# Raw-Bass two-layer graph kernel: an on-device test for adjacency entries other than 0 and 1, and a conditional general recomputation path on four engines

A Trainium2 kernel in raw Bass, reviewed for correctness before it was run.

## The reference

~~~python
import numpy as np
import jax
import jax.numpy as jnp
def _softmax(x, axis=-1):
    return jax.nn.softmax(x, axis=axis)
def _gelu(x):
    return jax.nn.gelu(x, approximate=True)
def _silu(x):
    return jax.nn.silu(x)
def _sigmoid(x):
    return jax.nn.sigmoid(x)
def _layernorm(x, axis=-1, eps=1e-05):
    m = jnp.mean(x, axis=axis, keepdims=True)
    v = jnp.var(x, axis=axis, keepdims=True)
    return (x - m) / jnp.sqrt(v + eps)
def _scatter_add(tgt, idx, src, axis=0):
    return tgt.at[idx].add(src)
def _segment_sum(src, seg, n):
    return jax.ops.segment_sum(src, seg, n)
kernel_name = 'mk_adj_resnorm_d2_adj_r2_de5e19'
def setup_inputs(seed: int=0):
    np.random.seed(seed)
    _w = jnp.asarray
    def _rec_inputs():
        import jax
        import jax.numpy as jnp
        _gk = jax.random.key(seed)
        x = -9.806e-05 + 1 * jax.random.normal(jax.random.fold_in(_gk, 1), (2048, 64), jnp.float32)
        _a = jax.random.bernoulli(jax.random.fold_in(_gk, 2), 0.000976562, (2048, 2048))
        _af = _a.astype(jnp.float32)
        adj = _af
        return (x, adj)
    x, adj = _rec_inputs()
    def _L0_gnn_setup():
        import jax, jax.numpy as jnp
        import numpy as np
        N, D_IN, D_OUT = (4096, 64, 64)
        MAX_NEIGH = 100
        DECAY = 0.5
        key = jax.random.key(seed)
        k1, k2, k3, k4 = jax.random.split(key, 4)
        stdv = 1.0 / np.sqrt(D_OUT)
        inputs = {'input': jax.random.normal(k1, (N, D_IN), dtype=jnp.float32), 'adj': jax.random.randint(k2, (N, N), 0, 2).astype(jnp.float32), 'weight': jax.random.uniform(k3, (D_IN, D_OUT), minval=-stdv, maxval=stdv, dtype=jnp.float32), 'bias': jax.random.uniform(k4, (D_OUT,), minval=-stdv, maxval=stdv, dtype=jnp.float32)}
        return inputs
    _L0_gnn_all = _L0_gnn_setup()
    _L0_gnn_in = {k: v for k, v in _L0_gnn_all.items() if k in ('weight', 'bias')}
    del _L0_gnn_all
    def _L1_gnn_setup():
        import jax, jax.numpy as jnp
        import numpy as np
        N, D_IN, D_OUT = (8192, 64, 64)
        AVG_DEG = 32.0
        L2_EPS = 1e-12
        key = jax.random.key(seed)
        kx, ka, kw, kb = jax.random.split(key, 4)
        X = jax.random.normal(kx, (N, D_IN), dtype=jnp.float32)
        adj = (jax.random.uniform(ka, (N, N)) < AVG_DEG / N).astype(jnp.float32)
        bound = 1.0 / np.sqrt(2 * D_IN)
        W = jax.random.uniform(kw, (2 * D_IN, D_OUT), dtype=jnp.float32, minval=-bound, maxval=bound)
        b = jax.random.uniform(kb, (D_OUT,), dtype=jnp.float32, minval=-bound, maxval=bound)
        return {'X': X, 'adj': adj, 'W': W, 'b': b}
    _L1_gnn_all = _L1_gnn_setup()
    _L1_gnn_in = {k: v for k, v in _L1_gnn_all.items() if k in ('W', 'b')}
    del _L1_gnn_all
    return {'x': x, 'adj': adj, 'L0_gnn_weight': _L0_gnn_in['weight'], 'L0_gnn_bias': _L0_gnn_in['bias'], 'L1_gnn_W': _L1_gnn_in['W'], 'L1_gnn_b': _L1_gnn_in['b']}
def reference(x, adj, L0_gnn_weight, L0_gnn_bias, L1_gnn_W, L1_gnn_b):
    import jax
    import jax.numpy as jnp
    def _L0_gnn_ref(input, adj, weight, bias):
        import jax, jax.numpy as jnp
        import numpy as np
        N, D_IN, D_OUT = (4096, 64, 64)
        MAX_NEIGH = 100
        DECAY = 0.5
        support = input @ weight
        mask = (adj != 0).astype(support.dtype)
        rank = jnp.cumsum(mask, axis=1)
        deg = rank[:, -1:]
        k = jnp.minimum(deg, float(MAX_NEIGH))
        pos = rank - (deg - k)
        w = mask * jnp.where(pos > 0, DECAY ** (k - pos), 0.0)
        out = w @ support + bias
        return out
    def _L1_gnn_ref(X, adj, W, b):
        import jax, jax.numpy as jnp
        import numpy as np
        N, D_IN, D_OUT = (8192, 64, 64)
        AVG_DEG = 32.0
        L2_EPS = 1e-12
        deg = jnp.clip(jnp.sum(adj, axis=1, keepdims=True) + 1.0, 1.0, None)
        h_neigh = (adj @ X + X) / deg
        concat = jnp.concatenate([X, h_neigh], axis=1)
        z = concat @ W + b
        out = jax.nn.relu(z)
        norm = jnp.linalg.norm(out, axis=1, keepdims=True)
        return out / jnp.maximum(norm, L2_EPS)
    x = _layernorm(x + _L0_gnn_ref(x, adj, L0_gnn_weight, L0_gnn_bias), axis=-1)
    x = _layernorm(x + _L1_gnn_ref(x, adj, L1_gnn_W, L1_gnn_b), axis=-1)
    return x
_drawn_inputs = setup_inputs
def setup_inputs(seed=0):
    import zlib
    import numpy as np
    out = dict(_drawn_inputs(seed))
    spreads = {}
    factors = {'L1_gnn_b': 3.942}
    for name, (base, spread) in spreads.items():
        noise = np.random.default_rng([zlib.crc32(name.encode()), seed]).standard_normal(out[name].shape)
        drawn = base * np.exp(spread * noise) if base else spread * noise
        out[name] = jnp.asarray(drawn.astype(out[name].dtype))
    for name, factor in factors.items():
        out[name] = (out[name] * factor).astype(out[name].dtype)
    return out
~~~

## The kernel before

This version passed the check below.

~~~python
from contextlib import ExitStack
import concourse.bass as bass
from concourse import mybir
P = 128
N, D = 2048, 64
NB = N // P
PARTS = 3
PD = PARTS * D
CH = 512
RT = CH // P
PAIRS = N // (2 * CH)
QB = 4
UNITS = 2 * NB // QB
RING = 8
WRING = 4
LAG = 3
PT = 2 * RT
SECOND = NB
FINISH = SECOND + LAG + 1
TS = 256
NEIGH = 100
EXP1 = 128
LN_EPS = 1e-5
SS_MIN = 1e-24
SUP_SCALE = 2.0 ** (127 - NEIGH)
LAYER1 = [(0, 0), (0, 1), (1, 0), (0, 2), (0, 3), (1, 1), (0, 4), (1, 2), (0, 5), (1, 3), (1, 4), (1, 5)]
LAST = 1
ALU = mybir.AluOpType
ACT = mybir.ActivationFunctionType
AX_X = mybir.AxisListType.X
F32 = mybir.dt.float32
BF16 = mybir.dt.bfloat16
I16 = mybir.dt.int16
def build(nc, x, adj, w0, b0, w1, b1, out):
    with ExitStack() as ctx:
        def sb(name, shape, dt):
            return ctx.enter_context(nc.sbuf_tensor(name, shape, dt))
        def psum(name, shape, dt):
            return ctx.enter_context(nc.psum_tensor(name, shape, dt))
        def sem(name):
            return ctx.enter_context(nc.semaphore(name))
        stage = sb("stage", [P, RING, RT, QB * P], F32)
        adjT = sb("adjT", [P, NB, N], BF16)
        wts = sb("wts", [P, 2, WRING, CH], BF16)
        xs = sb("xs", [P, NB, D], F32)
        xb = sb("xb", [P, NB, D], F32)
        xT = sb("xT", [P, NB // 2, P], F32)
        sup32 = sb("sup32", [P, NB, D], F32)
        left32 = sb("left32", [P, NB, D], F32)
        sup = sb("sup", [P, NB, PD], BF16)
        x1 = sb("x1", [P, NB, D], F32)
        x1T = sb("x1T", [P, PT // 2, P], F32)
        yu = sb("yu", [P, NB, 2, D], F32)
        ysp = sb("ysp", [P, NB, PD + 2], BF16)
        suffix = sb("suffix", [P, P], BF16)
        rest = sb("rest", [P, P], BF16)
        ident16 = sb("ident16", [P, P], BF16)
        ident32 = sb("ident32", [P, P], F32)
        wd0 = sb("wd0", [P, 2, D], F32)
        wd1 = sb("wd1", [P, 2, 2, D], F32)
        b0row = sb("b0row", [P, D], F32)
        b1row = sb("b1row", [P, D], F32)
        t0 = sb("t0", [P, 2 * PT, D], F32)
        t1 = sb("t1", [P, 2 * PT, D], F32)
        t2 = sb("t2", [P, 2 * PT, D], F32)
        var = sb("var", [P, 2, 2 * PT], F32)
        root = sb("root", [P, 2, 2 * PT], F32)
        small = sb("small", [P, 4, 2 * PT], F32)
        outs = sb("outs", [P, NB, D], F32)
        acc = psum("acc", [P, PT, TS], F32)
        tmp = psum("tmp", [P, 2, CH], F32)
        cnt = psum("cnt", [P, 2, CH], F32)
        agg = [cnt[:, :, :].rearrange("p b (h n) -> p (b h) n", h=2), acc[:, 0:RT, :], acc[:, RT:PT, :],
               tmp[:, :, :].rearrange("p b (h n) -> p (b h) n", h=2)]
        x_loaded = [sem(f"x_loaded{h}") for h in range(2)]
        w0_loaded = sem("w0_loaded")
        par_loaded = sem("par_loaded")
        adj_loaded = [sem(f"adj_loaded{i}") for i in range(RING)]
        wd_zeroed = sem("wd_zeroed")
        zeroed = sem("zeroed")
        ident32_ready = sem("ident32_ready")
        consts = sem("consts")
        xT_done = sem("xT_done")
        xT_ready = sem("xT_ready")
        sup_done = sem("sup_done")
        sup_steps = sem("sup_steps")
        sup_left = sem("sup_left")
        biased = sem("biased")
        scaled = sem("scaled")
        added = sem("added")
        squared = sem("squared")
        normed = sem("normed")
        summed = sem("summed")
        centred = sem("centred")
        spreads = sem("spreads")
        sup_ready = sem("sup_ready")
        tmp_full = sem("tmp_full")
        tmp_read = sem("tmp_read")
        cnt_done = [sem(f"cnt_done{i}") for i in range(2)]
        w_ready = [sem(f"w_ready{i}") for i in range(2)]
        w_used = [sem(f"w_used{i}") for i in range(2)]
        acc_read = sem("acc_read")
        x1_ready = sem("x1_ready")
        y_ready = sem("y_ready")
        diag_ready = sem("diag_ready")
        agg_done = sem("agg_done")
        chain = sem("chain")
        to_root = sem("to_root")
        rooted = sem("rooted")
        out_ready = sem("out_ready")
        stored = sem("stored")
        groups = [(p, NB // 2 - 1 - k, c) for p in range(PAIRS) for k in range(NB // 2) for c in range(2)]
        fills = []
        for i, g in enumerate(groups):
            if i == FINISH + 5:
                fills += [("x1T", 0)]
            if i == FINISH + 6:
                fills += [("yu", 0, 0), ("yu", 0, 1)]
            fills.append(("adj", g))
        fills += [("x1T", 1), ("yu", 1, 0), ("yu", 1, 1)]
        number = {f: i for i, f in enumerate(fills)}
        def unit(p, bp, c):
            return p * UNITS + (NB // QB - 1 - bp // 2) * 2 + c
        def nth(p, b):
            return p * NB + NB - 1 - b
        x_v = x.rearrange("(t p) d -> p t d", p=P)
        out_v = out.rearrange("(t p) d -> p t d", p=P)
        adj_v = adj.rearrange("(c r p) (q n) -> c q p r n", r=RT, p=P, n=QB * P)
        block = ctx.enter_context(nc.Block())
        @block.sync
        def _(sp):
            for h in (1, 0):
                sp.dma_start(xs[:, h * PT:(h + 1) * PT, :], x_v[:, h * PT:(h + 1) * PT, :]).then_inc(x_loaded[h], 16)
            for p in range(PAIRS):
                for q in range(NB // QB):
                    for c in range(2):
                        u = p * UNITS + 2 * q + c
                        if u >= RING:
                            v = u - RING
                            old = (v // UNITS, 2 * (NB // QB - 1 - v % UNITS // 2), v % 2)
                            sp.wait_ge(tmp_full, number[("adj", old)] + 1)
                        sp.dma_start(stage[:, u % RING, :, :],
                                     adj_v[2 * p + c, NB // QB - 1 - q]).then_inc(adj_loaded[u % RING], 16)
            for g in range(2):
                sp.wait_ge(out_ready, g + 1)
                sp.dma_start(out_v[:, g * PT:(g + 1) * PT, :],
                             outs[:, g * PT:(g + 1) * PT, :]).then_inc(stored, 16)
            sp.wait_ge(stored, 32)
        @block.gpsimd
        def _(pool):
            nc.gpsimd.memset(ident32[:], 0.0).then_inc(zeroed, 1)
            nc.gpsimd.memset(ident16[:], 0.0).then_inc(zeroed, 1)
            nc.gpsimd.memset(suffix[:], -float(EXP1)).then_inc(zeroed, 1)
            nc.gpsimd.memset(rest[:], -float(EXP1)).then_inc(zeroed, 1)
            def select(t, op, fill, s=1):
                return nc.gpsimd.affine_select(out=t[:, :], in_=t[:, :], compare_op=op, fill=fill, base=0,
                                               pattern=[[-s, P]], channel_multiplier=s)
            pool.wait_ge(zeroed, 4)
            select(ident32, ALU.not_equal, 1.0).then_inc(ident32_ready, 1)
            select(ident16, ALU.not_equal, 1.0).then_inc(consts, 1)
            pool.wait_ge(consts, 1)
            select(suffix, ALU.is_ge, 0.0).then_inc(consts, 1)
            select(rest, ALU.is_ge, 0.0, -1).then_inc(consts, 1)
            pool.wait_ge(consts, 3)
            select(suffix, ALU.not_equal, float(EXP1 * NEIGH)).then_inc(consts, 1)
            select(rest, ALU.not_equal, -float(EXP1 * (NEIGH + 1))).then_inc(consts, 1)
            nc.gpsimd.memset(ysp[:, :, PD:PD + 2], 1.0).then_inc(consts, 1)
            for p in range(PAIRS):
                for c in range(2):
                    pool.wait_ge(cnt_done[c], (p + 1) * NB)
                for b in range(p * PT, (p + 1) * PT):
                    d = adjT[:, b, b * P:(b + 1) * P]
                    nc.gpsimd.tensor_tensor(d, d, ident16[:, :], ALU.add).then_inc(diag_ready, 1)
                pool.wait_ge(tmp_read, number[("yu", p, 1)] + 1)
                u = yu[:, p * PT:(p + 1) * PT, 1, :]
                nc.gpsimd.tensor_tensor(u, u, b1row[:, :].unsqueeze(1).to_broadcast([P, PT, D]),
                                        ALU.add).then_inc(biased, 1)
            pool.wait_ge(biased, PAIRS)
            for g, step in LAYER1:
                v = slice(PT * g, PT * g + PT)
                if step == 0:
                    pool.wait_ge(scaled, g + 1)
                    nc.gpsimd.tensor_tensor(t0[:, v, :], t0[:, v, :], yu[:, v, 1, :], ALU.add).then_inc(added, 1)
                if step == 2 and g < LAST:
                    pool.wait_ge(normed, g + 1)
                    nc.gpsimd.tensor_tensor(t0[:, v, :], t0[:, v, :], x1[:, v, :], ALU.add).then_inc(summed, 1)
        @block.scalar
        def _(act):
            act.wait_ge(wd_zeroed, 2)
            for h in range(2):
                act.dma_start(wd0[h * D:(h + 1) * D, h, :], w0).then_inc(w0_loaded, 16)
            act.dma_start(b0row[:, :], b0.partition_broadcast(P)).then_inc(par_loaded, 16)
            act.dma_start(b1row[:, :], b1.partition_broadcast(P)).then_inc(par_loaded, 16)
            for h in range(2):
                act.dma_start(wd1[h * D:(h + 1) * D, h, 0, :], w1[D:2 * D, :]).then_inc(par_loaded, 16)
                act.dma_start(wd1[h * D:(h + 1) * D, h, 1, :], w1[0:D, :]).then_inc(par_loaded, 16)
            for k, h in enumerate((1, 0)):
                act.wait_ge(xT_done, k + 1)
                nc.scalar.copy(xT[:, 4 * h:4 * h + 4, :],
                               acc[:, 2 * h:2 * h + 2, :].rearrange("p a (b n) -> p (a b) n", n=P)).then_inc(xT_ready, 1)
            for k, h in enumerate((1, 0)):
                v = slice(h * PT, (h + 1) * PT)
                act.wait_ge(sup_done, k + 1)
                nc.scalar.activation(sup32[:, v, :], acc[:, 4 + 2 * h:6 + 2 * h, :].rearrange("p a (b d) -> p (a b) d", d=D),
                                     ACT.Copy, scale=SUP_SCALE).then_inc(sup_steps, 1)
                act.wait_ge(sup_steps, 3 * k + 1)
                nc.scalar.copy(sup[:, v, 0:D], sup32[:, v, :]).then_inc(sup_steps, 1)
                act.wait_ge(sup_left, k + 1)
                nc.scalar.copy(sup[:, v, D:2 * D], left32[:, v, :]).then_inc(sup_steps, 1)
            def take_root(n, k, v):
                act.wait_ge(to_root, n + 1)
                nc.scalar.activation(root[:, k, v], var[:, k, v], ACT.Sqrt).then_inc(rooted, 1)
            for p in range(PAIRS):
                for b in reversed(range(NB)):
                    for c in range(2):
                        n = nth(p, b)
                        act.wait_ge(cnt_done[c], n + 1)
                        if n >= WRING:
                            act.wait_ge(w_used[c], n - WRING + 1)
                        nc.scalar.activation(wts[:, c, b % WRING, :].bitcast(I16), cnt[:, c, :],
                                             ACT.Relu).then_inc(w_ready[c], 1)
                    if p == 1 and b == NB - 3 - LAG:
                        take_root(0, 0, slice(0, PT))
            take_root(1, 0, slice(0, PT))
            n = 2
            for g, step in LAYER1:
                v = slice(PT * g, PT * g + PT)
                if step == 0:
                    act.wait_ge(added, g + 1)
                    nc.scalar.activation(t1[:, v, :], t0[:, v, :], ACT.Relu).then_inc(squared, 1)
                    act.wait_ge(squared, 2 * g + 1)
                    nc.scalar.activation(t2[:, v, :], t1[:, v, :], ACT.Square).then_inc(squared, 1)
                if step == 1 or step == 4:
                    take_root(n, 1 if step == 1 else 0, v)
                    n += 1
                if step == 3:
                    act.wait_ge(centred, g + 1)
                    nc.scalar.activation(t1[:, v, :], t2[:, v, :], ACT.Square).then_inc(spreads, 1)
        @block.vector
        def _(dve):
            steps = [0]
            def link(ins):
                steps[0] += 1
                ins.then_inc(chain, 1)
                dve.wait_ge(chain, steps[0])
            roots = [0]
            def tmp_bank(f):
                n = number[f]
                dve.wait_ge(tmp_full, n + 1)
                return tmp[:, n % 2, :]
            def spread(v):
                return v.unsqueeze(2).to_broadcast([P, v.shape[1], D])
            def inverse_root(k, v):
                roots[0] += 1
                dve.wait_ge(rooted, roots[0])
                y, h = small[:, 2, v], small[:, 3, v]
                link(nc.vector.reciprocal(y, root[:, k, v]))
                link(nc.vector.tensor_tensor(h, y, y, ALU.mult))
                link(nc.vector.scalar_tensor_tensor(out=h, in0=h, scalar=-0.5, in1=var[:, k, v],
                                                    op0=ALU.mult, op1=ALU.mult))
                link(nc.vector.scalar_tensor_tensor(out=h, in0=h, scalar=1.5, in1=y, op0=ALU.add, op1=ALU.mult))
                return spread(h)
            def center(v):
                link(nc.vector.reduce_sum(small[:, 0, v], t0[:, v, :], AX_X))
                link(nc.vector.scalar_tensor_tensor(out=t2[:, v, :], in0=spread(small[:, 0, v]), scalar=-1.0 / D,
                                                    in1=t0[:, v, :], op0=ALU.mult, op1=ALU.add))
            def variance(k, v):
                link(nc.vector.tensor_tensor(t1[:, v, :], t2[:, v, :], t2[:, v, :], ALU.mult))
                link(nc.vector.reduce_sum(small[:, 1, v], t1[:, v, :], AX_X))
                nc.vector.tensor_scalar(var[:, k, v], small[:, 1, v], 1.0 / D, LN_EPS,
                                        ALU.mult, ALU.add).then_inc(to_root, 1)
            def finish_layer0(p, step):
                v, w = slice(0, PT), slice(p * PT, (p + 1) * PT)
                if step == 0:
                    for c in range(2):
                        dve.wait_ge(w_used[c], (p + 1) * NB)
                        sums = acc[:, c * RT:(c + 1) * RT, 0:PD].rearrange("p t (k d) -> p t d k", k=PARTS)
                        nc.vector.reduce_sum(t0[:, c * RT:(c + 1) * RT, :], sums, AX_X).then_inc(acc_read, 1)
                if step == 1:
                    dve.wait_ge(acc_read, 2 * p + 2)
                    link(nc.vector.tensor_tensor(t0[:, v, :], t0[:, v, :], xb[:, w, :], ALU.add))
                    center(v)
                if step == 2:
                    variance(0, v)
                if step == 4:
                    r = inverse_root(0, v)
                    nc.vector.tensor_tensor(x1[:, w, :], t2[:, v, :], r, ALU.mult).then_inc(x1_ready, 1)
                if step == 5:
                    bank = tmp_bank(("x1T", p))
                    nc.vector.tensor_copy(x1T[:, :, :], bank.rearrange("p (k n) -> p k n", k=4)).then_inc(tmp_read, 1)
                if step == 6:
                    for h in range(2):
                        bank = tmp_bank(("yu", p, h))
                        t = p * PT + h * RT
                        nc.vector.tensor_copy(yu[:, t:t + RT, :, :],
                                              bank.rearrange("p (t s d) -> p t s d", t=RT, s=2)).then_inc(tmp_read, 1)
                    dve.wait_ge(tmp_read, number[("yu", p, 1)] + 1)
                if step == 7:
                    link(nc.vector.tensor_copy(ysp[:, w, 0:D], yu[:, w, 0, :]))
                    link(nc.vector.tensor_tensor(t0[:, v, :], yu[:, w, 0, :], ysp[:, w, 0:D], ALU.subtract))
                    link(nc.vector.tensor_copy(ysp[:, w, D:2 * D], t0[:, v, :]))
                    nc.vector.tensor_tensor(ysp[:, w, 2 * D:3 * D], t0[:, v, :], ysp[:, w, D:2 * D],
                                            ALU.subtract).then_inc(y_ready, 1)
            nc.vector.memset(wd0[:], 0.0).then_inc(wd_zeroed, 1)
            nc.vector.memset(wd1[:], 0.0).then_inc(wd_zeroed, 1)
            for i, g in enumerate(groups):
                p, bp, c = g
                if i in (1, 3):
                    k = i // 2
                    v = slice((1 - k) * PT, (2 - k) * PT)
                    dve.wait_ge(sup_steps, 3 * k + 2)
                    nc.vector.tensor_tensor(left32[:, v, :], sup32[:, v, :], sup[:, v, 0:D],
                                            ALU.subtract).then_inc(sup_left, 1)
                    dve.wait_ge(sup_steps, 3 * k + 3)
                    nc.vector.tensor_tensor(sup[:, v, 2 * D:3 * D], left32[:, v, :], sup[:, v, D:2 * D],
                                            ALU.subtract).then_inc(sup_ready, 1)
                if i == 6:
                    dve.wait_ge(par_loaded, 16 * 6)
                    dve.wait_ge(x_loaded[0], 16)
                    dve.wait_ge(x_loaded[1], 16)
                    link(nc.vector.tensor_tensor(xb[:, :, :], xs[:, :, :],
                                                 b0row[:, :].unsqueeze(1).to_broadcast([P, NB, D]), ALU.add))
                if i >= FINISH:
                    finish_layer0(0, i - FINISH)
                bank = tmp_bank(("adj", g))
                i0 = (2 * p + c) * CH
                nc.vector.tensor_copy(adjT[:, 2 * bp:2 * bp + 2, i0:i0 + CH],
                                      bank.bitcast(BF16).rearrange("p (k n) -> p k n", k=2)).then_inc(tmp_read, 1)
            for step in range(8):
                finish_layer0(1, step)
            def layer1(g, step):
                v = slice(PT * g, PT * g + PT)
                a, b, c = t0[:, v, :], t1[:, v, :], t2[:, v, :]
                if step == 0:
                    for q in (2 * g, 2 * g + 1):
                        u = slice(RT * q, RT * q + RT)
                        dve.wait_ge(agg_done, q + 1)
                        nc.vector.tensor_scalar(small[:, 2, u], agg[q][:, :, PD], 1.0, None,
                                                ALU.max).then_inc(chain, 1)
                        nc.vector.reduce_sum(t0[:, u, :], agg[q][:, :, 0:PD].rearrange("p t (k d) -> p t d k", k=PARTS),
                                             AX_X).then_inc(chain, 1)
                    steps[0] += 4
                    dve.wait_ge(chain, steps[0])
                    link(nc.vector.reciprocal(small[:, 3, v], small[:, 2, v]))
                    nc.vector.tensor_tensor(a, a, spread(small[:, 3, v]), ALU.mult).then_inc(scaled, 1)
                if step == 1:
                    dve.wait_ge(squared, 2 * g + 2)
                    link(nc.vector.reduce_sum(small[:, 0, v], c, AX_X))
                    nc.vector.tensor_scalar(var[:, 1, v], small[:, 0, v], SS_MIN, None, ALU.max).then_inc(to_root, 1)
                if step == 2:
                    r = inverse_root(1, v)
                    nc.vector.tensor_tensor(a, b, r, ALU.mult).then_inc(normed, 1)
                if step == 3:
                    if g == LAST:
                        dve.wait_ge(normed, g + 1)
                        link(nc.vector.tensor_tensor(a, a, x1[:, v, :], ALU.add))
                    else:
                        dve.wait_ge(summed, g + 1)
                    link(nc.vector.reduce_sum(small[:, 0, v], a, AX_X))
                    nc.vector.scalar_tensor_tensor(out=c, in0=spread(small[:, 0, v]), scalar=-1.0 / D, in1=a,
                                                   op0=ALU.mult, op1=ALU.add).then_inc(centred, 1)
                if step == 4:
                    dve.wait_ge(spreads, g + 1)
                    link(nc.vector.reduce_sum(small[:, 1, v], b, AX_X))
                    nc.vector.tensor_scalar(var[:, 0, v], small[:, 1, v], 1.0 / D, LN_EPS,
                                            ALU.mult, ALU.add).then_inc(to_root, 1)
                if step == 5:
                    dve.wait_ge(centred, g + 1)
                    r = inverse_root(0, v)
                    nc.vector.tensor_tensor(outs[:, v, :], c, r, ALU.mult).then_inc(out_ready, 1)
            for g, step in LAYER1:
                layer1(g, step)
        @block.tensor
        def _(pe):
            def tmp_bank(f):
                n = number[f]
                if n >= 2:
                    pe.wait_ge(tmp_read, n - 1)
                return tmp[:, n % 2, :]
            def transpose_adj(i):
                p, bp, c = groups[i]
                u = unit(p, bp, c)
                pe.wait_ge(adj_loaded[u % RING], 16 * (u // RING + 1))
                bank = tmp_bank(("adj", groups[i])).bitcast(BF16)
                halves = stage[:, u % RING, :, :].bitcast(BF16)
                for k in range(2):
                    for r in range(RT):
                        j0 = ((2 * bp + k) % QB) * P
                        last = nc.tensor.transpose(bank[:, k * CH + r * P:k * CH + (r + 1) * P],
                                                   halves[:, r, 2 * j0 + 1:2 * (j0 + P):2], ident16[:, :])
                last.then_inc(tmp_full, 1)
            def count(p, b, c):
                n = nth(p, b)
                i0 = (2 * p + c) * CH
                if n >= 1:
                    pe.wait_ge(w_ready[c], n)
                pe.wait_ge(tmp_read, number[("adj", (p, b // 2, c))] + 1)
                if b < NB - 1:
                    nc.tensor.matmul(cnt[:, c, :], rest[:, :], adjT[:, b + 1, i0:i0 + CH], start=False, stop=False,
                                     skip_group_check=True)
                nc.tensor.matmul(cnt[:, c, :], suffix[:, :], adjT[:, b, i0:i0 + CH], start=(b == NB - 1), stop=True,
                                 skip_group_check=True).then_inc(cnt_done[c], 1)
            def weigh(p, b, c):
                n = nth(p, b)
                pe.wait_ge(w_ready[c], n + 1)
                if p == 0 and b in (NB - 1, PT - 1):
                    pe.wait_ge(sup_ready, 1 if b >= PT else 2)
                if b == NB - 1 and p > 0:
                    pe.wait_ge(acc_read, 2 * (p - 1) + c + 1)
                for r in range(RT):
                    last = nc.tensor.matmul(acc[:, c * RT + r, 0:PD], wts[:, c, b % WRING, r * P:(r + 1) * P],
                                            sup[:, b, :], start=(b == NB - 1 and r % 2 == 0), stop=(b == 0),
                                            skip_group_check=True)
                last.then_inc(w_used[c], 1)
            def transpose_x1(p):
                pe.wait_ge(x1_ready, p + 1)
                bank = tmp_bank(("x1T", p))
                for k in range(4):
                    t = p * PT + 2 * k
                    last = nc.tensor.transpose(bank[:, k * P:(k + 1) * P],
                                               x1[:, t:t + 2, :].rearrange("p t d -> p (t d)"), ident32[:, :])
                last.then_inc(tmp_full, 1)
            def multiply_x1(p):
                pe.wait_ge(par_loaded, 16 * 6)
                pe.wait_ge(tmp_read, number[("x1T", p)] + 1)
                for h in range(2):
                    bank = tmp_bank(("yu", p, h))
                    for k in range(2):
                        last = nc.tensor.matmul(bank[:, k * TS:(k + 1) * TS], x1T[:, 2 * h + k, :],
                                                wd1[:, :, :, :].rearrange("p t s d -> p (t s d)"),
                                                start=True, stop=True)
                    last.then_inc(tmp_full, 1)
            def aggregate(g, half):
                for r in range(RT):
                    t = g * RT + r
                    for b in range(half * PT, half * PT + PT):
                        last = nc.tensor.matmul(agg[g][:, r, 0:PD + 1], adjT[:, b, t * P:(t + 1) * P],
                                                ysp[:, b, 0:PD + 1], start=(b == 0 and r % 2 == 0),
                                                stop=(b == NB - 1), skip_group_check=True)
                if half == 1:
                    last.then_inc(agg_done, 1)
            pe.wait_ge(ident32_ready, 1)
            for n, h in enumerate((1, 0)):
                pe.wait_ge(x_loaded[h], 16)
                for k in range(4):
                    t = h * PT + 2 * k
                    last = nc.tensor.transpose(acc[:, 2 * h + k // 2, (k % 2) * P:(k % 2 + 1) * P],
                                               xs[:, t:t + 2, :].rearrange("p t d -> p (t d)"), ident32[:, :])
                last.then_inc(xT_done, 1)
            pe.wait_ge(consts, 1)
            transpose_adj(0)
            pe.wait_ge(w0_loaded, 32)
            for n, h in enumerate((1, 0)):
                pe.wait_ge(xT_ready, n + 1)
                for k in range(4):
                    last = nc.tensor.matmul(acc[:, 4 + 2 * h + k // 2, (k % 2) * P:(k % 2 + 1) * P],
                                            xT[:, 4 * h + k, :], wd0[:, :, :].rearrange("p t d -> p (t d)"),
                                            start=True, stop=True)
                last.then_inc(sup_done, 1)
            transpose_adj(1)
            pe.wait_ge(consts, 6)
            blocks = [(p, b) for p in range(PAIRS) for b in reversed(range(NB))]
            for n, (p, b) in enumerate(blocks):
                for c in range(2):
                    count(p, b, c)
                    if n >= LAG:
                        weigh(*blocks[n - LAG], c)
                    if c == 0 and n + 2 < len(groups):
                        if n + 2 == FINISH + 5:
                            transpose_x1(0)
                        if n + 2 == FINISH + 6:
                            multiply_x1(0)
                        transpose_adj(n + 2)
            for n in range(len(blocks) - LAG, len(blocks)):
                weigh(*blocks[n], 0)
                weigh(*blocks[n], 1)
            pe.wait_ge(y_ready, 1)
            pe.wait_ge(diag_ready, PT)
            aggregate(0, 0)
            pe.wait_ge(acc_read, 2 * PAIRS)
            aggregate(1, 0)
            aggregate(2, 0)
            transpose_x1(1)
            multiply_x1(1)
            pe.wait_ge(tmp_read, len(fills))
            aggregate(3, 0)
            pe.wait_ge(y_ready, 2)
            pe.wait_ge(diag_ready, NB)
            for g in range(NB // RT):
                aggregate(g, 1)
_INS = ['x', 'adj', 'L0_gnn_weight', 'L0_gnn_bias', 'L1_gnn_W', 'L1_gnn_b']
_OUTS = [((N, D), 'float32')]
def kernel(**inputs):
    import numpy as _np
    import concourse.bacc as _bacc
    from concourse import mybir as _mybir
    from concourse.bass_utils import run_bass_kernel_spmd as _run
    nc = _bacc.Bacc("TRN2", target_bir_lowering=False, num_devices=1)
    arrays, args = {}, []
    for name in _INS:
        a = _np.ascontiguousarray(inputs[name])
        arrays[f"in_{name}_dram"] = a
        args.append(nc.dram_tensor(f"in_{name}_dram", a.shape, _mybir.dt.from_np(a.dtype), kind="ExternalInput").ap())
    for i, (shape, dtype) in enumerate(_OUTS):
        dt = _mybir.dt.from_np(_np.dtype(dtype))
        args.append(nc.dram_tensor(f"out_{i}_dram", shape, dt, kind="ExternalOutput").ap())
    build(nc, *args)
    r = _run(nc, [arrays], core_ids=[0])
    return r.results[0]["out_0_dram"]
~~~

## The change

The fast kernel reads only the upper half of each adjacency float and relies on entries being exactly 0 or 1. This version has VectorE test every staged adjacency block while it is still in SBUF, and reduces the findings to one integer through a tiny matmul. SyncE, ScalarE, VectorE and TensorE then load that integer and branch. If any entry is neither 0 nor 1, they recompute both layers row block by row block in fp32 with runtime loops, reusing the staging ring as scratch, and overwrite the output.

~~~diff
--- before.py
+++ after.py
@@ -21,8 +21,9 @@
 NEIGH = 100
 EXP1 = 128
 LN_EPS = 1e-5
 SS_MIN = 1e-24
+GENERAL_STEPS = (12, 20)
 SUP_SCALE = 2.0 ** (127 - NEIGH)
 LAYER1 = [(0, 0), (0, 1), (1, 0), (0, 2), (0, 3), (1, 1), (0, 4), (1, 2), (0, 5), (1, 3), (1, 4), (1, 5)]
 LAST = 1
 ALU = mybir.AluOpType
@@ -30,8 +31,9 @@
 AX_X = mybir.AxisListType.X
 F32 = mybir.dt.float32
 BF16 = mybir.dt.bfloat16
 I16 = mybir.dt.int16
+I32 = mybir.dt.int32
 def build(nc, x, adj, w0, b0, w1, b1, out):
     with ExitStack() as ctx:
         def sb(name, shape, dt):
             return ctx.enter_context(nc.sbuf_tensor(name, shape, dt))
@@ -66,8 +68,20 @@
         var = sb("var", [P, 2, 2 * PT], F32)
         root = sb("root", [P, 2, 2 * PT], F32)
         small = sb("small", [P, 4, 2 * PT], F32)
         outs = sb("outs", [P, NB, D], F32)
+        verdict = sb("verdict", [P, CH * 2], BF16)
+        odd = sb("odd", [P, SECOND * 2], F32)
+        odd_sum = sb("odd_sum", [P, 1], F32)
+        ones = sb("ones", [P, 1], F32)
+        weighted = sb("weighted", [P, 1], I32)
+        def over_stage(k):
+            return stage[:, k, :, :].rearrange("p r n -> p (r n)")
+        g_adj, g_keep, g_decay, g_wts, g_opT, g_least = (over_stage(k) for k in (0, 1, 2, 4, 5, 6))
+        g_ends = stage[:, 3, 0, 0:1]
+        g_decay1 = stage[:, 2:4, :, :].rearrange("p k r n -> p (k r n)")[:, 1:N + 1]
+        g_y = over_stage(7)[:, 0:NB * (D + 2)].rearrange("p (t n) -> p t n", t=NB)
+        g_sup = left32
         acc = psum("acc", [P, PT, TS], F32)
         tmp = psum("tmp", [P, 2, CH], F32)
         cnt = psum("cnt", [P, 2, CH], F32)
         agg = [cnt[:, :, :].rearrange("p b (h n) -> p (b h) n", h=2), acc[:, 0:RT, :], acc[:, RT:PT, :],
@@ -107,8 +121,24 @@
         chain = sem("chain")
         to_root = sem("to_root")
         rooted = sem("rooted")
         out_ready = sem("out_ready")
+        looked = sem("looked")
+        odd_ready = sem("odd_ready")
+        weighted_ready = sem("weighted_ready")
+        g_start = sem("g_start")
+        g_loaded = sem("g_loaded")
+        g_operand = sem("g_operand")
+        g_turned = sem("g_turned")
+        g_turned_read = sem("g_turned_read")
+        g_product = sem("g_product")
+        g_done = sem("g_done")
+        g_chain = sem("g_chain")
+        g_to_root = sem("g_to_root")
+        g_rooted = sem("g_rooted")
+        g_x1 = sem("g_x1")
+        g_y_done = sem("g_y_done")
+        g_stored = sem("g_stored")
         stored = sem("stored")
         groups = [(p, NB // 2 - 1 - k, c) for p in range(PAIRS) for k in range(NB // 2) for c in range(2)]
         fills = []
         for i, g in enumerate(groups):
@@ -117,8 +147,9 @@
             if i == FINISH + 6:
                 fills += [("yu", 0, 0), ("yu", 0, 1)]
             fills.append(("adj", g))
         fills += [("x1T", 1), ("yu", 1, 0), ("yu", 1, 1)]
+        fills += [("odd",)]
         number = {f: i for i, f in enumerate(fills)}
         def unit(p, bp, c):
             return p * UNITS + (NB // QB - 1 - bp // 2) * 2 + c
         def nth(p, b):
@@ -138,15 +169,29 @@
                         if u >= RING:
                             v = u - RING
                             old = (v // UNITS, 2 * (NB // QB - 1 - v % UNITS // 2), v % 2)
                             sp.wait_ge(tmp_full, number[("adj", old)] + 1)
+                            sp.wait_ge(looked, groups.index(old) + 1)
                         sp.dma_start(stage[:, u % RING, :, :],
                                      adj_v[2 * p + c, NB // QB - 1 - q]).then_inc(adj_loaded[u % RING], 16)
             for g in range(2):
                 sp.wait_ge(out_ready, g + 1)
                 sp.dma_start(out_v[:, g * PT:(g + 1) * PT, :],
                              outs[:, g * PT:(g + 1) * PT, :]).then_inc(stored, 16)
             sp.wait_ge(stored, 32)
+            sp.wait_ge(weighted_ready, 1)
+            with sp.If(sp.value_load(weighted[0:1, 0:1]) > 0):
+                sp.wait_ge(g_start, 1)
+                for layer in range(2):
+                    with sp.Fori(0, NB) as t:
+                        n = t + layer * NB
+                        with sp.If(n > 0):
+                            sp.wait_ge(g_done, n)
+                        sp.dma_start(g_adj, adj[bass.ds(t * P, P), :]).then_inc(g_loaded, 16)
+                        if layer == 1:
+                            sp.wait_ge(g_done, n + 1)
+                            sp.dma_start(out[bass.ds(t * P, P), :], outs[:, 0, :]).then_inc(g_stored, 16)
+                            sp.wait_ge(g_stored, t * 16 + 16)
         @block.gpsimd
         def _(pool):
             nc.gpsimd.memset(ident32[:], 0.0).then_inc(zeroed, 1)
             nc.gpsimd.memset(ident16[:], 0.0).then_inc(zeroed, 1)
@@ -235,8 +280,13 @@
                     n += 1
                 if step == 3:
                     act.wait_ge(centred, g + 1)
                     nc.scalar.activation(t1[:, v, :], t2[:, v, :], ACT.Square).then_inc(spreads, 1)
+            act.wait_ge(weighted_ready, 1)
+            with act.If(act.value_load(weighted[0:1, 0:1]) > 0):
+                with act.Fori(0, 3 * NB) as n:
+                    act.wait_ge(g_to_root, n + 1)
+                    nc.scalar.activation(root[:, 0, 0:1], var[:, 0, 0:1], ACT.Sqrt).then_inc(g_rooted, 1)
         @block.vector
         def _(dve):
             steps = [0]
             def link(ins):
@@ -300,8 +350,14 @@
                     link(nc.vector.tensor_tensor(t0[:, v, :], yu[:, w, 0, :], ysp[:, w, 0:D], ALU.subtract))
                     link(nc.vector.tensor_copy(ysp[:, w, D:2 * D], t0[:, v, :]))
                     nc.vector.tensor_tensor(ysp[:, w, 2 * D:3 * D], t0[:, v, :], ysp[:, w, D:2 * D],
                                             ALU.subtract).then_inc(y_ready, 1)
+            def look(i):
+                p, bp, c = groups[i]
+                a = stage[:, unit(p, bp, c) % RING, 2 * (1 - bp % 2):2 * (1 - bp % 2) + 2, :]
+                nc.vector.scalar_tensor_tensor(out=verdict[:, :].rearrange("p (r n) -> p r n", r=2), in0=a, scalar=1.0,
+                                               in1=a, op0=ALU.is_equal, op1=ALU.not_equal,
+                                               accum_out=odd[:, i:i + 1]).then_inc(looked, 1)
             nc.vector.memset(wd0[:], 0.0).then_inc(wd_zeroed, 1)
             nc.vector.memset(wd1[:], 0.0).then_inc(wd_zeroed, 1)
             for i, g in enumerate(groups):
                 p, bp, c = g
@@ -325,10 +381,18 @@
                 bank = tmp_bank(("adj", g))
                 i0 = (2 * p + c) * CH
                 nc.vector.tensor_copy(adjT[:, 2 * bp:2 * bp + 2, i0:i0 + CH],
                                       bank.bitcast(BF16).rearrange("p (k n) -> p k n", k=2)).then_inc(tmp_read, 1)
+                look(i)
+            nc.vector.memset(ones[:, :], 1.0).then_inc(odd_ready, 1)
+            dve.wait_ge(looked, len(groups))
+            nc.vector.reduce_sum(odd_sum[:, :], odd[:, :], AX_X).then_inc(odd_ready, 1)
             for step in range(8):
                 finish_layer0(1, step)
+            bank = tmp_bank(("odd",))
+            nc.vector.tensor_copy(weighted[0:1, :], bank[0:1, 0:1]).then_inc(tmp_read, 1)
+            dve.wait_ge(tmp_read, len(fills))
+            nc.vector.sem_inc(weighted_ready, 1)
             def layer1(g, step):
                 v = slice(PT * g, PT * g + PT)
                 a, b, c = t0[:, v, :], t1[:, v, :], t2[:, v, :]
                 if step == 0:
@@ -369,8 +433,91 @@
                     r = inverse_root(0, v)
                     nc.vector.tensor_tensor(outs[:, v, :], c, r, ALU.mult).then_inc(out_ready, 1)
             for g, step in LAYER1:
                 layer1(g, step)
+            def general(layer, t):
+                n, k = t + layer * NB, [0]
+                base = 2 + layer * (GENERAL_STEPS[0] * NB + 1)
+                def glink(ins):
+                    k[0] += 1
+                    ins.then_inc(g_chain, 1)
+                    dve.wait_ge(g_chain, t * GENERAL_STEPS[layer] + (base + k[0]))
+                def groot(m):
+                    dve.wait_ge(g_rooted, m + 1)
+                    y, h = small[:, 2, 0:1], small[:, 3, 0:1]
+                    glink(nc.vector.reciprocal(y, root[:, 0, 0:1]))
+                    glink(nc.vector.tensor_tensor(h, y, y, ALU.mult))
+                    glink(nc.vector.scalar_tensor_tensor(out=h, in0=h, scalar=-0.5, in1=var[:, 0, 0:1],
+                                                         op0=ALU.mult, op1=ALU.mult))
+                    glink(nc.vector.scalar_tensor_tensor(out=h, in0=h, scalar=1.5, in1=y, op0=ALU.add, op1=ALU.mult))
+                    return h
+                def gnorm(m, dst, done):
+                    glink(nc.vector.reduce_sum(small[:, 0, 0:1], a, AX_X))
+                    glink(nc.vector.scalar_tensor_tensor(out=c, in0=small[:, 0, 0:1].to_broadcast([P, D]),
+                                                         scalar=-1.0 / D, in1=a, op0=ALU.mult, op1=ALU.add))
+                    glink(nc.vector.tensor_tensor(b, c, c, ALU.mult))
+                    glink(nc.vector.reduce_sum(small[:, 1, 0:1], b, AX_X))
+                    nc.vector.tensor_scalar(var[:, 0, 0:1], small[:, 1, 0:1], 1.0 / D, LN_EPS,
+                                            ALU.mult, ALU.add).then_inc(g_to_root, 1)
+                    r = groot(m)
+                    nc.vector.tensor_scalar(dst, c, r, None, ALU.mult).then_inc(done, 1)
+                a, b, c = t0[:, 0, :], t1[:, 0, :], t2[:, 0, :]
+                dve.wait_ge(g_loaded, n * 16 + 16)
+                if layer == 0:
+                    glink(nc.vector.tensor_scalar(g_keep, g_adj, 0.0, 0.5, ALU.is_equal, ALU.max))
+                    glink(nc.vector.tensor_tensor_scan(g_decay[:, ::-1], g_keep[:, ::-1], g_least, 1.0,
+                                                       ALU.mult, ALU.max))
+                    nc.vector.tensor_tensor(g_wts, g_decay1, g_decay, ALU.subtract).then_inc(g_operand, 1)
+                else:
+                    nc.vector.tensor_copy(g_wts, g_adj).then_inc(g_operand, 1)
+                dve.wait_ge(g_turned, n + 1)
+                nc.vector.tensor_copy(g_opT, acc[:, :, :].rearrange("p t n -> p (t n)")).then_inc(g_turned_read, 1)
+                dve.wait_ge(g_product, n + 1)
+                if layer == 0:
+                    glink(nc.vector.tensor_tensor(a, tmp[:, 0, 0:D], xb[:, bass.ds(t, 1), :].rearrange("p t d -> p (t d)"),
+                                                  ALU.add))
+                    glink(nc.vector.tensor_copy(b, a))
+                    gnorm(t, x1[:, bass.ds(t, 1), :].rearrange("p t d -> p (t d)"), g_done)
+                else:
+                    y = g_y[:, bass.ds(t, 1), 0:D].rearrange("p t d -> p (t d)")
+                    u = yu[:, bass.ds(t, 1), 1, :].rearrange("p t d -> p (t d)")
+                    glink(nc.vector.tensor_scalar(small[:, 2, 0:1], tmp[:, 0, D:D + 1], 1.0, 1.0, ALU.add, ALU.max))
+                    glink(nc.vector.reciprocal(small[:, 3, 0:1], small[:, 2, 0:1]))
+                    glink(nc.vector.tensor_tensor(a, tmp[:, 0, 0:D], y, ALU.add))
+                    glink(nc.vector.scalar_tensor_tensor(out=a, in0=a, scalar=small[:, 3, 0:1], in1=u,
+                                                         op0=ALU.mult, op1=ALU.add))
+                    glink(nc.vector.tensor_scalar(a, a, 0.0, None, ALU.max))
+                    glink(nc.vector.tensor_tensor(b, a, a, ALU.mult))
+                    glink(nc.vector.reduce_sum(small[:, 0, 0:1], b, AX_X))
+                    nc.vector.tensor_scalar(var[:, 0, 0:1], small[:, 0, 0:1], SS_MIN, None, ALU.max).then_inc(g_to_root, 1)
+                    r = groot(t * 2 + NB)
+                    glink(nc.vector.scalar_tensor_tensor(out=a, in0=a, scalar=r,
+                                                         in1=x1[:, bass.ds(t, 1), :].rearrange("p t d -> p (t d)"),
+                                                         op0=ALU.mult, op1=ALU.add))
+                    gnorm(t * 2 + NB + 1, outs[:, 0, :], g_done)
+                assert k[0] == GENERAL_STEPS[layer], k[0]
+            dve.wait_ge(weighted_ready, 1)
+            with dve.If(dve.value_load(weighted[0:1, 0:1]) > 0):
+                dve.wait_ge(stored, 32)
+                nc.vector.memset(g_least, 2.0 ** -NEIGH).then_inc(g_chain, 1)
+                nc.vector.tensor_scalar(g_sup[:, :, :], sup32[:, :, :], 2.0 / SUP_SCALE, None, ALU.mult).then_inc(g_chain, 1)
+                nc.vector.memset(g_ends, 1.0).then_inc(g_start, 1)
+                dve.wait_ge(g_start, 1)
+                dve.wait_ge(g_chain, 2)
+                with dve.Fori(0, NB) as t:
+                    general(0, t)
+                dve.wait_ge(g_x1, 1)
+                nc.vector.tensor_copy(xT[:, :, :], acc[:, 0:RT, :].rearrange("p a (b n) -> p (a b) n", n=P)).then_inc(g_x1, 1)
+                dve.wait_ge(g_x1, 3)
+                yv = acc[:, :, :].rearrange("p k (t s d) -> p (k t) s d", t=2, s=2)
+                nc.vector.tensor_copy(g_y[:, :, 0:D], yv[:, :, 0, :]).then_inc(g_y_done, 1)
+                nc.vector.memset(g_y[:, :, D:D + 2], 1.0).then_inc(g_y_done, 1)
+                nc.vector.tensor_tensor(yu[:, :, 1, :], yv[:, :, 1, :],
+                                        b1row[:, :].unsqueeze(1).to_broadcast([P, NB, D]), ALU.add).then_inc(g_y_done, 1)
+                dve.wait_ge(g_y_done, 3)
+                nc.vector.memset(t1[:, 0, :], 0.0).then_inc(g_chain, 1)
+                with dve.Fori(0, NB) as t:
+                    general(1, t)
         @block.tensor
         def _(pe):
             def tmp_bank(f):
                 n = number[f]
@@ -429,8 +576,21 @@
                         last = nc.tensor.matmul(bank[:, k * TS:(k + 1) * TS], x1T[:, 2 * h + k, :],
                                                 wd1[:, :, :, :].rearrange("p t s d -> p (t s d)"),
                                                 start=True, stop=True)
                     last.then_inc(tmp_full, 1)
+            def general(layer, t):
+                n = t + layer * NB
+                pe.wait_ge(g_operand, n + 1)
+                for b in range(NB):
+                    last = nc.tensor.transpose(acc[:, b // 2, (b % 2) * P:(b % 2 + 1) * P],
+                                               g_wts[:, b * P:(b + 1) * P], ident32[:, :])
+                last.then_inc(g_turned, 1)
+                pe.wait_ge(g_turned_read, n + 1)
+                for b in range(NB):
+                    right, w = (g_sup, D) if layer == 0 else (g_y, D + 1)
+                    last = nc.tensor.matmul(tmp[:, 0, 0:w], g_opT[:, b * P:(b + 1) * P], right[:, b, 0:w],
+                                            start=(b == 0), stop=(b == NB - 1))
+                last.then_inc(g_product, 1)
             def aggregate(g, half):
                 for r in range(RT):
                     t = g * RT + r
                     for b in range(half * PT, half * PT + PT):
@@ -481,14 +641,35 @@
             aggregate(1, 0)
             aggregate(2, 0)
             transpose_x1(1)
             multiply_x1(1)
+            pe.wait_ge(odd_ready, 2)
+            nc.tensor.matmul(tmp_bank(("odd",))[0:1, 0:1], odd_sum[:, :], ones[:, :], start=True,
+                             stop=True).then_inc(tmp_full, 1)
             pe.wait_ge(tmp_read, len(fills))
             aggregate(3, 0)
             pe.wait_ge(y_ready, 2)
             pe.wait_ge(diag_ready, NB)
             for g in range(NB // RT):
                 aggregate(g, 1)
+            pe.wait_ge(weighted_ready, 1)
+            with pe.If(pe.value_load(weighted[0:1, 0:1]) > 0):
+                pe.wait_ge(g_start, 1)
+                with pe.Fori(0, NB) as t:
+                    general(0, t)
+                pe.wait_ge(g_done, NB)
+                for k in range(NB // 2):
+                    last = nc.tensor.transpose(acc[:, k // 2, (k % 2) * P:(k % 2 + 1) * P],
+                                               x1[:, 2 * k:2 * k + 2, :].rearrange("p t d -> p (t d)"), ident32[:, :])
+                last.then_inc(g_x1, 1)
+                pe.wait_ge(g_x1, 2)
+                for k in range(NB // 2):
+                    last = nc.tensor.matmul(acc[:, k, :], xT[:, k, :], wd1[:, :, :, :].rearrange("p t s d -> p (t s d)"),
+                                            start=True, stop=True)
+                last.then_inc(g_x1, 1)
+                pe.wait_ge(g_y_done, 3)
+                with pe.Fori(0, NB) as t:
+                    general(1, t)
 _INS = ['x', 'adj', 'L0_gnn_weight', 'L0_gnn_bias', 'L1_gnn_W', 'L1_gnn_b']
 _OUTS = [((N, D), 'float32')]
 def kernel(**inputs):
     import numpy as _np
~~~

## The check

The check is the build for the chip, then a run in the instruction-level simulator with its race detector on. The run must end, and the outputs must be finite and agree with the reference within bounds. The ways it can end:

A. it passes
B. a data race: two accesses to the same memory (SBUF, PSUM or DRAM) that nothing orders, a PSUM bank conflict among them
C. a semaphore race: a wait that different increments can meet, or an increment or clear that is not ordered with a wait and can change what the wait sees
D. deadlock or hang: instructions wait on each other for ever, whether the build finds the cycle, the simulator stops, or the run times out
E. NaN or inf turns up in an output or on the way
F. wrong values: finite, but they differ from the reference by more than the check allows
G. a read of memory that was never written or still holds another tile's data, or an access out of bounds
H. the build refuses the kernel: no space, an operand or instruction that the hardware rules do not allow, or a check of the builder such as low-precision accumulation
I. the chip stops the program with an error

## The review, before the run

The reference draws `adj` from a Bernoulli and casts it, so every entry is 0 or 1. `look` computes `(a == 1.0) != a`, which is 0 for both values. Every column of `odd` is then 0, `weighted` is 0, and no `If` body runs. The general path must still build. The probe and the tail handshake do run.

**Stage ring.** `look(i)` reads `stage` after the copy of group i.
- DVE has then waited on `tmp_full` for that group. PE waited on `adj_loaded` before it, so the load is ordered transitively.
- For reuse, SP waits `looked >= groups.index(old) + 1`. For u = 8, v = 0 and old = (0, 6, 0), index 2, so the wait is for 3. Groups 0 and 2 are the two halves of that unit, and both looks lie within the first three.
- The last unit, u = 15, gives old = (0, 0, 1), index 15, and waits for 16.
- The `tmp_full` wait that covers PE's reads stays in place.
- The new wait adds no cycle: the 16 looks of pair 0 need only pair 0 loads.

**Probe coverage.** `2 * (1 - bp % 2)` picks rows 0:2 for odd `bp` and 2:4 for even `bp`, so each unit is covered once. There are 32 groups and `SECOND * 2` = 32 columns of `odd`. All are written, and `dve.wait_ge(looked, len(groups))` precedes the reduction.

**Scratch `verdict`, the place that deserves the least trust.** Every `look` overwrites it and nothing reads it. Between look(i) and look(i+1) the only wait is `tmp_full`, which reaches back two fills, so no semaphore orders the two writes. Both are VectorE instructions in one in-order queue, and this is write after write. The documented same-engine danger, in the Trainium skill's VectorE page, is a read of a result still in flight, and every read here is waited for. A detector that demands a semaphore for same-engine write after write would object.

**tmp fills.** There are 32 adj, 2 x1T, 4 yu and 1 odd, which makes 39.
- `("odd",)` is number 38, so it uses bank 0. PE waits `tmp_read >= 37`, meaning `("yu", 1, 0)`, the previous user of bank 0 (number 36), has been copied.
- DVE may still read bank 1, which is a different bank.
- DVE waits for `tmp_full` 39, copies, and raises `tmp_read` to 39. PE waits `len(fills)` = 39 before `aggregate(3, 0)` reuses both banks.
- The 1×1 matmul has `start=True`. The later aggregation starts again in each bank, so written bits are clean.

**Flag.** `odd_ready` gets 2 increments, both issued before `finish_layer0(1, ...)`, and PE waits for 2. This closes no cycle, because DVE reaches the odd copy after step 7 and PE's odd matmul needs only step 6. `weighted_ready` rises after `dve.wait_ge(tmp_read, len(fills))`, so the write to `weighted` is complete before any `value_load`. Only element [0:1, 0:1] is read, and it is written.

**Space.** The existing tensors take 206,656 bytes per partition. The additions are 2048 + 128 + 12, about 208,850 in total. That is below the about 208 KiB left after the DMA scratch. Sixteen new semaphores bring the kernel to 64.

**Building the dormant path.**
- `GENERAL_STEPS` holds: layer 0 has 2 + 2 + 4 + 4 = 12 links; layer 1 has 7 + 4 + 1 + 4 + 4 = 20. The assertion passes.
- Views fit: `g_decay1` takes 1:2049 of 4096, `g_y` takes 1056 of 2048, and `acc` holds 8 × 256 = 2048 columns, so sixteen transposes fill it.
- `yv` splits 256 into 2 × 2 × 64, matching the columns of `wd1`.
- Matmul outputs stay within one bank.
- Residual risk lies in runtime waits, the reversed scan view and `accum_out` with `not_equal`. The accumulator destination is fp32; only the discarded output is bf16.

**Numerics.** The fast path's arithmetic is unchanged, so agreement should match the earlier version.

Chances: A 71%, B 12%, C 2%, D 3%, E 1%, F 2%, G 1%, H 7%, I 1%.

Forecast: A

## The result

The version failed with a data race.

~~~text
RaceCondition: Single-core race (core 0)
WRITE(verdict) without proper synchronization with prior op WRITE(verdict) which is DVE instruction #8, but this WRITE is only synchronized with DVE instructions through #5.
Prior Instruction I-470 : DVE TensorScalarPtr out=[dt.bfloat16@verdict_set:[[1024, 128], [1, 1024]], dt.float32@odd_set+1:[[32, 128], [1, 1]]] in=[dt.float32@stage_set+2048:[[16384, 128], [1, 1024]], 1, dt.float32@stage_set+2048:[[16384, 128], [1, 1024]]] op0=AluOpType.is_equal reverse0=False op1=AluOpType.not_equal reverse1=False apply_transpose=False is_tensor_scalar_addr=False is_scalar_tensor_tensor=True is_tensor_tensor_scan=False negate_second_output=False  update:S[looked]++1
Current Instruction I-473 : DVE TensorScalarPtr out=[dt.bfloat16@verdict_set:[[1024, 128], [1, 1024]], dt.float32@odd_set+2:[[32, 128], [1, 1]]] in=[dt.float32@stage_set+1024:[[16384, 128], [1, 1024]], 1, dt.float32@stage_set+1024:[[16384, 128], [1, 1024]]] op0=AluOpType.is_equal reverse0=False op1=AluOpType.not_equal reverse1=False apply_transpose=False is_tensor_scalar_addr=False is_scalar_tensor_tensor=True is_tensor_tensor_scan=False negate_second_output=False  update:S[looked]++1
~~~

## The repair

A later version passed the same check. Against the failing version:

~~~diff
--- before.py
+++ after.py
@@ -184,13 +184,12 @@
                 for layer in range(2):
                     with sp.Fori(0, NB) as t:
                         n = t + layer * NB
-                        with sp.If(n > 0):
-                            sp.wait_ge(g_done, n)
+                        sp.wait_ge(g_done, n + 1)
                         sp.dma_start(g_adj, adj[bass.ds(t * P, P), :]).then_inc(g_loaded, 16)
                         if layer == 1:
-                            sp.wait_ge(g_done, n + 1)
+                            sp.wait_ge(g_done, n + 2)
                             sp.dma_start(out[bass.ds(t * P, P), :], outs[:, 0, :]).then_inc(g_stored, 16)
-                            sp.wait_ge(g_stored, t * 16 + 16)
+                sp.wait_ge(g_stored, 16 * NB)
         @block.gpsimd
         def _(pool):
             nc.gpsimd.memset(ident32[:], 0.0).then_inc(zeroed, 1)
@@ -352,6 +351,8 @@
                     nc.vector.tensor_tensor(ysp[:, w, 2 * D:3 * D], t0[:, v, :], ysp[:, w, D:2 * D],
                                             ALU.subtract).then_inc(y_ready, 1)
             def look(i):
+                if i > 0:
+                    dve.wait_ge(looked, i)
                 p, bp, c = groups[i]
                 a = stage[:, unit(p, bp, c) % RING, 2 * (1 - bp % 2):2 * (1 - bp % 2) + 2, :]
                 nc.vector.scalar_tensor_tensor(out=verdict[:, :].rearrange("p (r n) -> p r n", r=2), in0=a, scalar=1.0,
@@ -436,7 +437,7 @@
                 layer1(g, step)
             def general(layer, t):
                 n, k = t + layer * NB, [0]
-                base = 2 + layer * (GENERAL_STEPS[0] * NB + 1)
+                base = 1 + layer * GENERAL_STEPS[0] * NB
                 def glink(ins):
                     k[0] += 1
                     ins.then_inc(g_chain, 1)
@@ -459,6 +460,8 @@
                     nc.vector.tensor_scalar(var[:, 0, 0:1], small[:, 1, 0:1], 1.0 / D, LN_EPS,
                                             ALU.mult, ALU.add).then_inc(g_to_root, 1)
                     r = groot(m)
+                    if layer == 1:
+                        dve.wait_ge(g_stored, t * 16)
                     nc.vector.tensor_scalar(dst, c, r, None, ALU.mult).then_inc(done, 1)
                 a, b, c = t0[:, 0, :], t1[:, 0, :], t2[:, 0, :]
                 dve.wait_ge(g_loaded, n * 16 + 16)
@@ -498,11 +501,12 @@
             dve.wait_ge(weighted_ready, 1)
             with dve.If(dve.value_load(weighted[0:1, 0:1]) > 0):
                 dve.wait_ge(stored, 32)
-                nc.vector.memset(g_least, 2.0 ** -NEIGH).then_inc(g_chain, 1)
+                nc.vector.memset(g_least, 2.0 ** -NEIGH).then_inc(g_done, 1)
                 nc.vector.tensor_scalar(g_sup[:, :, :], sup32[:, :, :], 2.0 / SUP_SCALE, None, ALU.mult).then_inc(g_chain, 1)
                 nc.vector.memset(g_ends, 1.0).then_inc(g_start, 1)
                 dve.wait_ge(g_start, 1)
-                dve.wait_ge(g_chain, 2)
+                dve.wait_ge(g_done, 1)
+                dve.wait_ge(g_chain, 1)
                 with dve.Fori(0, NB) as t:
                     general(0, t)
                 dve.wait_ge(g_x1, 1)
@@ -514,7 +518,6 @@
                 nc.vector.tensor_tensor(yu[:, :, 1, :], yv[:, :, 1, :],
                                         b1row[:, :].unsqueeze(1).to_broadcast([P, NB, D]), ALU.add).then_inc(g_y_done, 1)
                 dve.wait_ge(g_y_done, 3)
-                nc.vector.memset(t1[:, 0, :], 0.0).then_inc(g_chain, 1)
                 with dve.Fori(0, NB) as t:
                     general(1, t)
         @block.tensor
@@ -656,7 +659,7 @@
                 pe.wait_ge(g_start, 1)
                 with pe.Fori(0, NB) as t:
                     general(0, t)
-                pe.wait_ge(g_done, NB)
+                pe.wait_ge(g_done, NB + 1)
                 for k in range(NB // 2):
                     last = nc.tensor.transpose(acc[:, k // 2, (k % 2) * P:(k % 2 + 1) * P],
                                                x1[:, 2 * k:2 * k + 2, :].rearrange("p t d -> p (t d)"), ident32[:, :])
~~~

## Which parts matter

Each of these was run through the same check:

- only the part of the repair at lines 187 to 193 (from `with sp.If(n > 0):`) of the failing version: failed with a data race, as before
- only the part of the repair at lines 355 to 355 (from `p, bp, c = groups[i]`) of the failing version: passed the check
- only the part of the repair at lines 439 to 462 (from `base = 2 + layer * (GENERAL_STEPS[0] * NB + 1)`) of the failing version: failed with a data race, as before
- only the part of the repair at lines 501 to 501 (from `nc.vector.memset(g_least, 2.0 ** -NEIGH).then_inc(g_chain, 1)`) of the failing version: failed with a data race, as before
- only the part of the repair at lines 505 to 505 (from `dve.wait_ge(g_chain, 2)`) of the failing version: failed with a data race, as before
- only the part of the repair at lines 517 to 659 (from `nc.vector.memset(t1[:, 0, :], 0.0).then_inc(g_chain, 1)`) of the failing version: failed with a data race, as before

## Why

**The fault.** Every `look(i)` writes the whole of one scratch tensor, `verdict`, declared once as `sb("verdict", [P, CH * 2], BF16)`. Its instruction ends in `.then_inc(looked, 1)`, but VectorE waits on `looked` only once, after the loop: `dve.wait_ge(looked, len(groups))`. Inside the loop, consecutive looks rewrite `verdict` with no wait made for that purpose.

**Counting to the message.** The tool's numbers match VectorE's program order, counted from 1 without the waits:

- #1 and #2 are the memsets of `wd0` and `wd1`.
- #3 is the `adjT` copy of i = 0, and #4 is `look(0)`.
- #5 and #6 are the two subtractions in `if i in (1, 3)` at i = 1.
- #7 is the `adjT` copy of i = 1, and #8 is `look(1)`.
- #9 is the copy of i = 2, and #10 is `look(2)`.

The prior instruction writes `odd_set+1` and the current one writes `odd_set+2`. They are therefore `look(1)`, #8, and `look(2)`.

**Why "through #5".** Two chains of waits bear on `look(2)`.

- For group 2, VectorE waits `tmp_full` to reach 3. Before that transpose PE waited `tmp_read` to reach 1, which is the copy #3.
- At i = 1, VectorE waited `sup_steps` to reach 3. ScalarE raised it to 3 only after `act.wait_ge(sup_left, k + 1)`, and `sup_left` comes from #5.

The best of these is #5, and `look(1)` is #8. The second chain also explains why the first pair is not reported: #5 lies after `look(0)`, #4, so `look(1)` is ordered behind it.

Where the fills of neighbouring groups follow each other directly, the `tmp_full` chain does not order their looks. It reaches back to the copy of two fills earlier, which stands before the previous look.

**The repair.** The lines that remove the fault are in `look`:

`if i > 0:`
`dve.wait_ge(looked, i)`

Only looks raise `looked`, one each, in VectorE's order. The value i is reached only when `look(i - 1)` has completed, so each write to `verdict` starts after the previous one. This is a real order and not a way around the check, although no result depends on it because nothing reads `verdict`. This part alone passed the check.

**Lines that have nothing to do with it.** The other parts change `g_done`, `g_stored`, the `g_chain` base and the removed `t1` memset. Each of them alone failed with a data race, as before. They all lie inside the `If` bodies or in `general`, which is called only there. With entries of 0 and 1 the flag is 0 and those bodies do not run.

**Not settled.** No run above shows the general path executing, so whether those other changes mend real faults there is not run. The repair in `look` alone passed with the original general path in place, which shows that the path builds; by the code it is skipped on this input.

## On a chip

No harm is shown: `verdict` is never read, so whichever write lands last changes no result, and the `odd` columns that matter are distinct and waited for before `reduce_sum`. This rests on the code. The Trainium skill's VectorE page reports stale same-engine reads after writes, and nothing shown measures two writes in succession.

## The review in hindsight

The review found the place, called it the one "that deserves the least trust", and still forecast A with 12% on B. What went wrong is the weight put on "Both are VectorE instructions in one in-order queue, and this is write after write."

The sentence is true of the code, but the forecast took queue order to count as synchronisation for the race detector, and only a later read to matter. It even wrote that a detector demanding a semaphore "would object", and left that open.

The code hinted the other way: `link` makes VectorE wait for its own instruction to finish although one queue holds them all. Those waits cover reads after writes, so they do not settle the question. `look` has no such wait.

Its statement that between looks "the only wait is `tmp_full`" is also incomplete. At i = 1 and i = 3 the `sup_steps` waits order the pair. Counting these would have given the first exposed pair, `look(1)` and `look(2)`.

## What to carry to other kernels

In hand-synchronised code, treat a scratch output that nobody reads like any other buffer: here two VectorE writes to the same bytes had to be ordered by a wait or an explicit drain to pass this check, while the TensorE matmuls that accumulate in `cnt` one after the other did not. When an instruction is added to a loop, list all its outputs, the discarded one included, and find for each the wait that proves the previous trip's write complete. Count how far back the existing waits reach: here they stopped at #5 while the previous writer was #8. A final wait after the loop does not order the trips among themselves.
